# A change to a kernel

A Trainium2 kernel in Tile. Each change is traced through the code before it is run; then its result is given, and at the end why.

## The inputs

From the reference program:

~~~python
kernel_name = 'mk_conv_attn_hybrid_d2_conv_nchw256_60f345'
~~~

The reference program's inputs, by name, type and shape:

~~~text
x: float32 [1, 256, 64, 64]
L0_conv_Wq: float32 [256, 256]
L0_conv_Wk: float32 [256, 256]
L0_conv_Wv: float32 [256, 256]
L0_conv_Wout: float32 [256, 768]
L0_conv_bout: float32 [256]
L1_attn_Wq: float32 [256, 256]
L1_attn_bq: float32 [256]
L1_attn_Wk: float32 [256, 256]
L1_attn_bk: float32 [256]
L1_attn_Wv: float32 [256, 256]
L1_attn_bv: float32 [256]
L1_attn_W1: float32 [256, 256]
L1_attn_b1: float32 [256]
L1_attn_W2: float32 [256, 256]
L1_attn_b2: float32 [256]
L1_attn_g_ln: float32 [256]
L1_attn_beta_ln: float32 [256]
L1_attn_g_lnff: float32 [256]
L1_attn_beta_lnff: float32 [256]
L1_ffn_Wr: float32 [256, 8]
L1_ffn_br: float32 [8]
L1_ffn_W1: float32 [8, 256, 512]
L1_ffn_b1: float32 [8, 512]
L1_ffn_W2: float32 [8, 512, 256]
L1_ffn_b2: float32 [8, 256]
L1_ffn_gamma: float32 [256]
L1_ffn_beta: float32 [256]
~~~

## The kernel

This version passes the check below. Parts that the changes do not touch are left out, as marked.

~~~python
from contextlib import ExitStack
import numpy as np
import concourse.bass as bass
import concourse.tile as tile
from concourse import mybir
from concourse._compat import with_exitstack
from concourse.masks import make_identity
F32 = mybir.dt.float32
BF16 = mybir.dt.bfloat16
I32 = mybir.dt.int32
AF = mybir.ActivationFunctionType
ALU = mybir.AluOpType
AX = mybir.AxisListType
PSUM = bass.MemoryType.PSUM
P = 128
D = 256
DC = D // P
HW = 64
N = HW * HW
NT = N // P
NQ = N // 512
NE = 8
FF = 512
FC = FF // P
HALF = (8, 16, 32)
# ... lines 26 to 28 left out
def window_tables():
    p = np.arange(P)
    spread = np.zeros((32, 2, P), np.float32)
    for r in range(8):
        spread[r, 0] = p // 16 == r
        spread[r, 1] = p % 8 == r
# ... lines 35 to 38 left out
    out = [spread]
    ry = np.arange(8)
    for half in HALF:
        x = np.arange(2 * half + 15) - half + 1
        kx = np.arange(16)[:, None]
        inx = (x - kx >= 1 - half) & (x - kx <= half)
        ky = np.arange(8)[:, None]
        sides = [ky >= ry, np.ones((8, 8), bool), ky < ry]
        if half > 8:
            del sides[1]
        b = np.zeros((32, len(sides), 8, len(x)), np.float32)
        for s, iny in enumerate(sides):
            b[0:8, s] = np.where(iny, 0.0, BLOCKED)[:, :, None]
            b[8:24, s] = np.where(inx, 0.0, BLOCKED)[:, None, :]
        out.append(b)
    for half in HALF[1:]:
        n = half // 8
        b = np.zeros((32, 2, 16 * n, 8), np.float32)
        kx, rx = np.arange(8)[:, None], np.arange(8)[None]
        for s, inx in enumerate((kx >= rx, kx < rx)):
# ... lines 59 to 61 left out
        out.append(b)
    return [np.tile(o.reshape(32, -1), (4, 1)).reshape(P, *o.shape[1:]) for o in out]
def window_masks():
    return window_tables()
def columns(half, kb):
    return max(0, 16 * kb - half + 1), min(HW, 16 * kb + half + 16)
class Part:
    def __init__(self, wi, vertical, tile, side, r0, r1, c0, c1, b0, d0, group):
        self.wi, self.vertical, self.tile, self.side = wi, vertical, tile, side
        self.r0, self.r1, self.c0, self.c1 = r0, r1, c0, c1
        self.b0, self.d0 = b0, d0
        self.group = group
        self.size = (r1 - r0) * (c1 - c0)
    def split(self, rows):
        at = self.r0 + rows
        return (
            Part(self.wi, self.vertical, self.tile, self.side, self.r0, at, self.c0, self.c1, self.b0, self.d0, self.group),
            Part(self.wi, self.vertical, self.tile, self.side, at, self.r1, self.c0, self.c1, self.b0, self.d0, self.group),
        )
def packed(parts):
    out, room = [[]], 512
    parts = list(parts)
    while parts:
        part = parts.pop(0)
        if part.size <= room:
            out[-1].append(part)
            room -= part.size
            continue
        rows = room // (part.c1 - part.c0)
        if rows * (part.c1 - part.c0) >= 96:
            first, rest = part.split(rows)
            out[-1].append(first)
            parts.insert(0, rest)
        else:
            parts.insert(0, part)
        out.append([])
        room = 512
    return out
def beside(wi, X):
    n = HALF[wi] // 8
    for side, kX in ((0, X - n), (1, X + n)):
        if not 0 <= kX < 8:
            continue
        c0 = 8 * X + (1 if side and X - n >= 0 else 0)
        for m in range(4):
            lo, hi = max(0, 2 * m - n + 1), min(7, 2 * m + n) + 1
            yield Part(wi, True, (m, kX), side, 8 * lo, 8 * hi, c0, 8 * X + 8,
                       -8 * (2 * m - n + 1), -8 * X, (wi, X))
def above(wi, Y):
    half = HALF[wi]
    n = half // 8
    for side, kY in enumerate((Y - 1, Y, Y + 1) if n == 1 else (Y - n, Y + n)):
        if not 0 <= kY < 8:
            continue
        r0 = 8 * Y + (1 if kY > Y else 0)
        for m in range(4):
            c0, c1 = columns(half, m)
            yield Part(wi, False, (kY, m), side, r0, 8 * Y + 8, c0, c1, -8 * Y, -(16 * m - half + 1), (wi, Y))
@with_exitstack
def conv_attn_hybrid(ctx: ExitStack, tc: tile.TileContext, a, out):
    nc = tc.nc
    const = ctx.enter_context(tc.tile_pool(name="const", bufs=1))
    ident = const.tile([P, P], F32, name="ident")
    make_identity(nc, ident)
# ... lines 126 to 128 left out
    nc.vector.memset(eps5, 1e-5)
    tok = ctx.enter_context(tc.tile_pool(name="tok", bufs=1))
    t = tok.tile([P, NT, D], F32, name="t")
    window_attention(tc, a, t, eps5, ident)
    causal_attention(tc, a, t, ident, eps5, folded(tc, ctx, a, ident))
    experts(tc, a, t, out, ident, ones, eps5)
def window_attention(tc, a, t, eps5, ident):
    nc = tc.nc
# ... lines 137 to 156 stand in the diff
            nc.gpsimd.dma_start(out=s, in_=a[f"mask{i}"])
            tables.append(s)
        spread, biases, sides = tables[0], tables[1:4], [None] + tables[4:6]
        for i in range(NT):
            nc.sync.dma_start(out=t[:, i, :], in_=a["xT"][i * P : (i + 1) * P, :])
        bo = w.tile([P, D], F32, name="l0bo")
        nc.gpsimd.dma_start(out=bo, in_=a["L0_bout"].partition_broadcast(P))
        eps6 = w.tile([P, 1], F32, name="eps6")
        nc.vector.memset(eps6, 1e-6)
        def blocks(m, size, value):
            nc.gpsimd.memset(m, value)
            mv = m.rearrange("p (b s) -> p b s", s=size)
            nc.gpsimd.affine_select(
                out=mv, in_=mv, compare_op=ALU.is_ge, fill=0.0,
                base=0, pattern=[[-size, P // size], [0, size]], channel_multiplier=1,
            )
            nc.gpsimd.affine_select(
                out=mv, in_=mv, compare_op=ALU.is_ge, fill=0.0,
                base=size - 1, pattern=[[size, P // size], [0, size]], channel_multiplier=-1,
            )
        heads = w.tile([P, P], F32, name="heads")
# ... lines 178 to 183 stand in the diff
        spreadh = w.tile([P, P], F32, name="spreadh")
        pt = psum()
        wide = sm.tile([P, 4, 32], F32, name="wide", bufs=1)
        nc.vector.tensor_copy(wide, sums.unsqueeze(1).to_broadcast([P, 4, 32]))
        nc.tensor.transpose(pt[:, 0:P], wide.rearrange("p w j -> p (w j)"), ident)
        nc.vector.tensor_copy(spreadh, pt[:, 0:P])
        norm = []
        for c in range(DC):
            st = sm.tile([P, NQ, 6], F32, name="st")
            for j in range(NQ):
                nc.vector.bn_stats(out=st[:, j, :], in_=raws[j // 2][:, c, (j % 2) * 512 : (j % 2 + 1) * 512])
            mv = sm.tile([P, 2], F32, name="mv")
            nc.vector.bn_aggr(out=mv, in_=st)
            pm = psum()
            nc.tensor.matmul(pm[:, 0:1], lhsT=groups, rhs=mv[:, 0:1], start=True, stop=True)
            gm = w.tile([P, 1], F32, name=f"gm{c}")
            nc.vector.tensor_copy(gm, pm[:, 0:1])
            d2 = sm.tile([P, 1], F32, name="d2")
            nc.vector.tensor_sub(d2, mv[:, 0:1], gm)
            nc.vector.tensor_mul(d2, d2, d2)
            nc.vector.tensor_add(d2, d2, mv[:, 1:2])
            pv = psum()
            nc.tensor.matmul(pv[:, 0:1], lhsT=groups, rhs=d2, start=True, stop=True)
            rs = w.tile([P, 1], F32, name=f"rs{c}")
# ... lines 208 to 221 stand in the diff
    for name in ("Wq", "Wk", "Wv"):
        s = w.tile([P, DC, P], F32, name=f"l0{name}")
        nc.gpsimd.dma_start(out=s, in_=a["L0_" + name].rearrange("(c p) e -> p c e", p=P)[:, :, oc])
        ws.append(s)
    wq, wk, wv = ws
# ... lines 227 to 233 stand in the diff
    ikv = big.tile([P, 9, 9, 32], F32, name="ikv")
    counter = [0]
    def evacuate(dst, src):
        counter[0] += 1
        if counter[0] % 8 in (1, 3, 5, 6, 0):
# ... lines 239 to 557 stand in the diff
    return o
def statistics(nc, pool, src, mv):
    st = pool.tile([P, 6], F32, name="lnst", bufs=4)
    nc.vector.bn_stats(out=st, in_=src)
    nc.vector.bn_aggr(out=mv, in_=st)
def rsqrt(nc, var, eps):
    nc.scalar.activation(var, var, AF.Sqrt, bias=eps)
    nc.vector.reciprocal(var, var)
BIG = NT - 20
def folded(tc, ctx, a, ident):
    nc = tc.nc
    w = ctx.enter_context(tc.tile_pool(name="fold", bufs=1))
# ... lines 570 to 573 left out
    with ExitStack() as tmp:
        s = tmp.enter_context(tc.tile_pool(name="foldsm", bufs=1))
        ps = tmp.enter_context(tc.tile_pool(name="foldps", bufs=2, space=PSUM))
        wT = {}
        for name in ("Wq", "Wk"):
# ... lines 579 to 581 left out
            for e in range(DC):
                pt = ps.tile([P, D], F32, name="pf")
                for c in range(DC):
                    nc.tensor.transpose(pt[:, c * P : (c + 1) * P], src[:, c, e * P : (e + 1) * P], ident)
                nc.vector.tensor_copy(dst[:, e, :], pt)
# ... lines 587 to 593 left out
        for c in range(DC):
            pm = ps.tile([P, D], F32, name="pf")
# ... lines 596 to 617 left out
def causal_attention(tc, a, t, ident, eps5, fold):
    nc = tc.nc
    mm, mb, wvu, bvc = fold
    with ExitStack() as ctx:
        w = ctx.enter_context(tc.tile_pool(name="l1w", bufs=1))
        big = ctx.enter_context(tc.tile_pool(name="l1big", bufs=1))
        sm = ctx.enter_context(tc.tile_pool(name="l1sm", bufs=2))
        ps = ctx.enter_context(tc.tile_pool(name="l1ps", bufs=2, space=PSUM))
# ... lines 626 to 645 left out
        after = w.tile([NT, D + 1], F32, name="after")
        def tokens(g):
# ... lines 648 to 653 left out
            for c in range(DC):
                pt = ps.tile([P, 512], F32, name="pt")
# ... lines 656 to 660 left out
        def values(g):
            for j in range(4 * g, 4 * g + 4):
                pv = ps.tile([P, 512], F32, name="po")
                for c in range(DC):
                    nc.tensor.matmul(pv[:, 0 : D + 1], lhsT=xT[:, c, j * P : (j + 1) * P], rhs=wvu[:, c, :],
                                     start=(c == 0), stop=(c == DC - 1))
                nc.vector.tensor_add(v[:, j, 1:], pv[:, 0 : D + 1], bvc)
        def queries(g):
            qT = sm.tile([P, DC, 512], F32, name="qT", bufs=3)
            for e in range(DC):
                pp = ps.tile([P, 512], F32, name="pm")
# ... lines 672 to 677 left out
            sums = w.tile([P, DC, NT], F32, name="sums")
# ... lines 679 to 684 left out
            pv = ps.tile([P, 512], F32, name="po")
# ... lines 686 to 691 left out
        qTs, atts, ss = {}, {}, {}
# ... lines 693 to 730 left out
                pt = ps.tile([P, 512], F32, name="pt")
# ... lines 732 to 740 left out
            def add(at):
                if at == 0:
                    state["acc"] = ps.tile([P, 512], F32, name="po")
                acc, sT = state["acc"][:, 0 : D + 1], state.pop(at)
                for j, (b, m) in enumerate(groups[at]):
                    rhs = v[:, b // P, 0 : D + 1] if m == P else after
                    nc.tensor.matmul(acc, lhsT=sT[0:m, j * P : (j + 1) * P], rhs=rhs, start=(b == 0), stop=(m != P))
                if at == len(groups) - 1:
                    finish(acc)
            def finish(acc):
                if g not in atts:
                    atts[g] = (sm.tile([P, 4, D], F32, name="att", bufs=3), sm.tile([P, 4, 2], F32, name="mvs", bufs=3), [])
                att, mvs, done = atts[g]
                xn = normalised(nc, sm, t[:, i, :], stats[:, i, 0:1], stats[:, i, 1:2], "xn", 5)
                l = sm.tile([P, 1], F32, name="l")
                nc.vector.reciprocal(l, acc[:, 0:1])
                aj = att[:, i - 4 * g, :]
                nc.vector.scalar_tensor_tensor(aj, acc[:, 1:], l, xn, op0=ALU.mult, op1=ALU.add)
                statistics(nc, sm, aj, mvs[:, i - 4 * g, :])
                done.append(i)
                if len(done) == 4:
                    later.extend(layers(g))
# ... lines 763 to 770 left out
            def first():
                rsqrt(nc, mvs[:, :, 1], eps5)
                for j in range(4):
                    aj = att[:, j, :]
                    nc.vector.tensor_scalar(aj, aj, mvs[:, j, 0:1], mvs[:, j, 1:2], op0=ALU.subtract, op1=ALU.mult)
# ... lines 776 to 778 left out
                    pt = ps.tile([P, 512], F32, name="pt")
# ... lines 780 to 786 left out
                    pp = ps.tile([P, 512], F32, name="pm")
# ... lines 788 to 791 left out
            def last():
                y, hT = att, state["hT"]
                mvy = sm.tile([P, 4, 2], F32, name="mvy")
                for j in range(4):
                    py = ps.tile([P, 512], F32, name="pm")
                    for c in range(DC):
                        nc.tensor.matmul(py[:, 0:D], lhsT=hT[:, c, j * P : (j + 1) * P], rhs=wt["W2"][:, c, :],
                                         start=(c == 0), stop=(c == DC - 1))
                    nc.vector.tensor_add(y[:, j, :], py[:, 0:D], row["b2"])
                    statistics(nc, sm, y[:, j, :], mvy[:, j, :])
                rsqrt(nc, mvy[:, :, 1], eps5)
                for j in range(4):
                    yj, tj = y[:, j, :], t[:, 4 * g + j, :]
                    nc.vector.tensor_scalar(yj, yj, mvy[:, j, 0:1], mvy[:, j, 1:2], op0=ALU.subtract, op1=ALU.mult)
                    nc.gpsimd.tensor_mul(yj, yj, row["g_lnff"])
                    nc.gpsimd.tensor_add(tj, tj, row["beta_lnff"])
                    nc.gpsimd.tensor_add(tj, tj, yj)
            return [first, turn, hidden, last]
        later = []
        with tc.manual_schedule(engines={mybir.EngineType.PE}):
# ... lines 812 to 857 left out
    def rows(name, n=NE):
# ... lines 859 to 865 left out
    before = pool.tile([1, NE, NE], F32, name="before")
# ... lines 867 to 879 left out
        nc.vector.tensor_reduce(m, x, AX.X, ALU.max, negate=True)
        e, s = rows(name + "e", n), rows(name + "s", 1)
        nc.scalar.activation(e, x, AF.Exp, bias=m, accum_out=s)
# ... lines 883 to 907 left out
        for at, what in ((i, ei), (2 + i, rw)):
# ... lines 909 to 930 left out
def experts(tc, a, t, out, ident, ones, eps5):
    nc = tc.nc
    with ExitStack() as ctx:
        w = ctx.enter_context(tc.tile_pool(name="l2w", bufs=1))
        sm = ctx.enter_context(tc.tile_pool(name="l2sm", bufs=2))
        ps = ctx.enter_context(tc.tile_pool(name="l2ps", bufs=2, space=PSUM))
# ... lines 937 to 966 left out
                at = sm.tile([P, 1], F32, name="at")
# ... lines 968 to 1000 left out
                py = ps.tile([P, D], F32, name="py")
# ... lines 1002 to 1047 left out
~~~

## The check

Each version is built for the chip and then run in the instruction-level simulator with its race detector on. The run must end, and the outputs must be finite and agree with the reference within bounds. A version can fail by a data race, a semaphore race, a deadlock, NaN or inf, wrong values, a read of memory that it has not written, or a refusal by the build. The simulator fills memory that was never written with NaN and refuses most reads of bytes that still belong to an earlier tile. Tile gives a tile its slot at its first write; tiles of one tag take their slots in the order in which the code first writes them, while other ready work may be reordered; a deadlock over slots is found when the kernel is built.

## Change 1, to the kernel above

~~~diff
--- before.py
+++ after.py
@@ -137,20 +137,23 @@
     with ExitStack() as ctx:
         w = ctx.enter_context(tc.tile_pool(name="l0w", bufs=1))
         big = ctx.enter_context(tc.tile_pool(name="l0big", bufs=1))
-        work = ctx.enter_context(tc.tile_pool(name="l0work", bufs=4))
+        work = ctx.enter_context(tc.tile_pool(name="l0work", bufs=3))
         sm = ctx.enter_context(tc.tile_pool(name="l0sm", bufs=2))
         dram = ctx.enter_context(tc.tile_pool(name="l0dram", bufs=1, space=bass.MemoryType.DRAM))
         ps = ctx.enter_context(tc.tile_pool(name="l0ps", bufs=6, space=PSUM))
         po = ctx.enter_context(tc.tile_pool(name="l0po", bufs=2, space=PSUM))
         def psum():
             return ps.tile([P, 512], F32, name="ps", tag="ps")
-        def load(m):
-            raw = work.tile([P, DC, 1024], F32, name="raw", tag="work")
+        def load(m, raw=None):
+            if raw is None:
+                raw = work.tile([P, DC, 1024], F32, name="raw", tag="work")
             xv = a["x"].rearrange("(c p) n -> p c n", p=P)
             for c in range(DC):
                 (nc.sync, nc.scalar)[c].dma_start(out=raw[:, c, :], in_=xv[:, c, m * 1024 : (m + 1) * 1024])
             return raw
-        raws = [load(m) for m in range(4)]
+        vh = big.tile([P, 32, P], F32, name="vh")
+        raws = [load(m) for m in range(3)]
+        raws.append(load(3, vh.rearrange("p j e -> p (j e)")[:, 0:2048].rearrange("p (c n) -> p c n", c=DC)))
         tables = []
         for i, o in enumerate(window_tables()):
             s = w.tile(list(o.shape), BF16, name=f"table{i}")
@@ -178,6 +181,9 @@
         blocks(heads, 32, 1.0)
         groups = w.tile([P, P], F32, name="groups")
         blocks(groups, 8, 0.125)
+        going = w.tile([P, 8, HW + 1], BF16, name="going")
+        nc.vector.memset(going, 1.0)
+        nc.vector.memset(going[:, :, 0:1], 0.0)
         sums = w.tile([P, 32], F32, name="sums")
         nc.vector.memset(sums, 0.0)
         nc.vector.tensor_copy(sums[:, 0:4], heads.rearrange("p (h e) -> p h e", e=32)[:, :, 0])
@@ -208,14 +214,18 @@
             nc.scalar.activation(rs, pv[:, 0:1], AF.Sqrt, bias=eps5)
             nc.vector.reciprocal(rs, rs)
             norm.append((gm, rs))
+        late = []
         for hg in range(2):
             window_heads(tc, a, t, ident, hg, norm, raws if hg == 0 else None, load, psum,
-                         (w, big, work, sm, dram, po), (spread, biases, sides), (heads, sums, spreadh, eps6, bo))
-def window_heads(tc, a, t, ident, hg, norm, raws, load, psum, pools, tables, consts):
+                         (w, big, work, sm, dram, po), (spread, biases, sides),
+                         (heads, sums, spreadh, eps6, bo, going), late, vh if hg == 0 else None)
+        for f in late:
+            f()
+def window_heads(tc, a, t, ident, hg, norm, raws, load, psum, pools, tables, consts, late, vh):
     nc = tc.nc
     w, big, work, sm, dram, po = pools
     spread, biases, sides = tables
-    heads, sums, spreadh, eps6, bo = consts
+    heads, sums, spreadh, eps6, bo, going = consts
     oc = slice(hg * P, (hg + 1) * P)
     hss = [slice(32 * h, 32 * h + 32) for h in range(4)]
     ws = []
@@ -227,7 +237,9 @@
     wo = w.tile([P, 3, D], F32, name="l0wo")
     nc.gpsimd.dma_start(out=wo, in_=a["L0_Wout"].rearrange("(w g p) e -> g p w e", g=2, p=P)[hg])
     q = big.tile([P, HW, HW], F32, name="q")
-    k = big.tile([P, 5, 1024], F32, name="k")
+    k = big.tile([P, 4, 1024], F32, name="k")
+    if raws is None:
+        vh = big.tile([P, 32, P], F32, name="vh")
     vscratch = dram.tile([4, 8, P, P], F32, name="vscratch")
     oscratch = [None] + [dram.tile([8, P, 512], F32, name=f"oscratch{wi}") for wi in (1, 2)]
     ik = big.tile([P, HW + 1, HW + 1], F32, name="ik")
@@ -239,319 +251,325 @@
             nc.scalar.activation(dst, src, AF.Relu)
         else:
             nc.vector.tensor_scalar_max(dst, src, 0.0)
-    class Ring:
-        def __init__(self, v, first, last):
-            self.v, self.first, self.last, self.acc, self.waiting, self.left = v, first, last, {}, None, {}
-        def expect(self, lists):
-            for parts in lists:
-                for part in parts:
-                    self.left[part.group] = self.left.get(part.group, 0) + 1
-        def push(self, parts):
-            got = [psum() for _ in range(4)]
-            at, spots = 0, []
+    accs, left, state, ys, waiting = {}, {}, {}, {}, []
+    def expect(lists):
+        for parts in lists:
             for part in parts:
-                spots.append(slice(at, at + part.size))
-                at += part.size
-            def views(part, spot):
-                rows, cols = slice(part.r0, part.r1), slice(part.c0, part.c1)
-                table = (sides if part.vertical else biases)[part.wi]
-                bias = table[:, part.side, part.r0 + part.b0 : part.r1 + part.b0, part.c0 + part.d0 : part.c1 + part.d0]
-                a_, b_ = part.tile
-                slot, at = (a_, b_) if part.vertical else ((a_ // 2 + 4) % 5, 4 * (a_ % 2) + b_)
-                keys = k[:, slot, at * P : (at + 1) * P]
-                return bias, keys, q[:, rows, cols]
-            for i, (part, spot) in enumerate(zip(parts, spots)):
-                bias, _, _ = views(part, spot)
-                for h, hs in enumerate(hss):
+                left[part.group] = left.get(part.group, 0) + 1
+    def push(parts):
+        got = [psum() for _ in range(4)]
+        at, spots = 0, []
+        for part in parts:
+            spots.append(slice(at, at + part.size))
+            at += part.size
+        for i, (part, spot) in enumerate(zip(parts, spots)):
+            table = (sides if part.vertical else biases)[part.wi]
+            bias = table[:, part.side, part.r0 + part.b0 : part.r1 + part.b0, part.c0 + part.d0 : part.c1 + part.d0]
+            for h, hs in enumerate(hss):
+                nc.tensor.matmul(
+                    got[h][:, spot].rearrange("p (y x) -> p y x", y=part.r1 - part.r0),
+                    lhsT=spread[hs, int(part.vertical), :], rhs=bias[hs],
+                    start=(i == 0), stop=False, skip_group_check=True,
+                )
+        for i, (part, spot) in enumerate(zip(parts, spots)):
+            a_, b_ = part.tile
+            keys = k[:, a_, b_ * P : (b_ + 1) * P] if part.vertical else state["kh"][:, 4 * a_ + b_, :]
+            for h, hs in enumerate(hss):
+                nc.tensor.matmul(
+                    got[h][:, spot].rearrange("p (y x) -> p y x", y=part.r1 - part.r0),
+                    lhsT=keys[hs], rhs=q[hs, part.r0 : part.r1, part.c0 : part.c1],
+                    start=False, stop=(i == len(parts) - 1), skip_group_check=True,
+                )
+        pm = work.tile([P, 4, 512], F32, name="pm", tag="work")
+        for h in range(4):
+            evacuate(pm[:, h, 0:at], got[h][:, 0:at])
+        waiting.append((parts, spots, pm))
+        if len(waiting) > 1:
+            add()
+    def add():
+        parts, spots, pm = waiting.pop(0)
+        for part, spot in zip(parts, spots):
+            group = part.group
+            fresh = group not in accs
+            if fresh:
+                accs[group] = po.tile([P, 512], F32, name="acc")
+                if not part.vertical and part.wi:
+                    inside(group, accs[group])
+                    fresh = False
+            left[group] -= 1
+            a_, b_ = part.tile
+            for h, hs in enumerate(hss):
+                if part.vertical:
+                    out = accs[group].rearrange("p (y x) -> p y x", x=8)[
+                        hs, part.r0 : part.r1, part.c0 % 8 : part.c0 % 8 + part.c1 - part.c0]
+                    v = state["v"][:, 8 * a_ + b_, hs]
+                else:
+                    out = accs[group].rearrange("p (y x) -> p y x", x=HW)[
+                        hs, part.r0 % 8 : part.r0 % 8 + part.r1 - part.r0, part.c0 : part.c1]
+                    v = vh[:, 4 * a_ + b_, hs]
+                nc.tensor.matmul(
+                    out, lhsT=v, rhs=pm[:, h, spot].rearrange("p (y x) -> p y x", y=part.r1 - part.r0),
+                    start=fresh, stop=(left[group] == 0), skip_group_check=True,
+                )
+            if left[group] == 0:
+                (store if part.vertical else finish)(group, accs.pop(group))
+    def store(group, acc):
+        wi, X = group
+        o = two.tile([P, 512], F32, name="ov")
+        nc.scalar.copy(o, acc)
+        nc.sync.dma_start(out=oscratch[wi][X], in_=o)
+    def inside(group, acc):
+        wi, Y = group
+        for X in range(8):
+            for h, hs in enumerate(hss):
+                nc.tensor.matmul(
+                    acc.rearrange("p (y x) -> p y x", x=HW)[hs, :, 8 * X : 8 * X + 8],
+                    lhsT=state["bd"][wi][:, X, h, :], rhs=q[:, 8 * Y : 8 * Y + 8, 8 * X : 8 * X + 8],
+                    start=(X == 0), stop=False, skip_group_check=True,
+                )
+    def finish(group, acc):
+        wi, Y = group
+        o = sm.tile([P, 512], F32, name="y", bufs=4)
+        rn = state["rn"][wi]
+        if wi == 0:
+            nc.vector.tensor_mul(o, acc, rn)
+        else:
+            view = lambda s: s.rearrange("p (y b x) -> p y b x", b=8, x=8)
+            nc.vector.tensor_add(view(o), view(acc), state["ov"][wi].rearrange("p b (y x) -> p y b x", x=8))
+            nc.gpsimd.tensor_mul(o, o, rn)
+        ys[wi, Y] = o
+    def boxes(Y):
+        y0, out = 8 * Y, []
+        for wi, half in enumerate(HALF):
+            if y0 + half >= HW:
+                hi = ik[:, HW : HW + 1, :].to_broadcast([P, 8, HW + 1])
+            else:
+                hi = ik[:, y0 + half : y0 + half + 8, :]
+            rows = sm.tile([P, 8, HW + 1], F32, name="rows", bufs=1)
+            if y0 - half < 0:
+                nc.gpsimd.tensor_copy(rows, hi)
+            else:
+                nc.gpsimd.tensor_sub(rows, hi, ik[:, y0 - half : y0 - half + 8, :])
+            box = sm.tile([P, 8, HW], F32, name="box", bufs=3)
+            nc.gpsimd.tensor_copy(box[:, :, 0:half], rows[:, :, half : 2 * half])
+            if half < 32:
+                nc.gpsimd.tensor_sub(
+                    box[:, :, half : HW - half], rows[:, :, 2 * half : HW], rows[:, :, 0 : HW - 2 * half]
+                )
+            nc.gpsimd.tensor_sub(
+                box[:, :, HW - half :],
+                rows[:, :, HW : HW + 1].to_broadcast([P, 8, half]),
+                rows[:, :, HW - 2 * half : HW - half],
+            )
+            nc.gpsimd.tensor_mul(box, box, q[:, y0 : y0 + 8, :])
+            out.append(box)
+        return out
+    def norms(boxed):
+        pn = psum()
+        for wi, box in enumerate(boxed):
+            nc.tensor.matmul(pn[32 * wi : 32 * wi + 32, :], lhsT=sums, rhs=box.rearrange("p y x -> p (y x)"),
+                             start=True, stop=True, skip_group_check=True)
+        r = sm.tile([96, 512], F32, name="r", bufs=1)
+        nc.scalar.activation(r, pn[0:96, :], AF.Identity, bias=eps6[0:96, :])
+        for j in range(4):
+            nc.vector.reciprocal(r[:, j * P : (j + 1) * P], r[:, j * P : (j + 1) * P])
+        return r
+    def spread_norms(r):
+        rns = []
+        for wi in range(3):
+            pn = psum()
+            nc.tensor.matmul(pn, lhsT=spreadh[32 * wi : 32 * wi + 32, :], rhs=r[32 * wi : 32 * wi + 32, :],
+                             start=True, stop=True)
+            rn = state["h"].tile([P, 512], F32, name=f"rn{wi}")
+            nc.scalar.copy(rn, pn)
+            rns.append(rn)
+        return rns
+    def states(Y):
+        out = [None]
+        for wi in (1, 2):
+            n = HALF[wi] // 8
+            rows = state["h"].tile([P, 9, 32], F32, name="srows")
+            nc.vector.tensor_sub(rows, ikv[:, min(8, Y + n), :, :], ikv[:, max(0, Y - n + 1), :, :])
+            st = state["h"].tile([P, 8, 32], F32, name="st8")
+            if n == 2:
+                nc.vector.tensor_copy(st[:, 0, :], rows[:, 2, :])
+                nc.vector.tensor_sub(st[:, 1:7, :], rows[:, 3:9, :], rows[:, 0:6, :])
+                nc.vector.tensor_sub(st[:, 7, :], rows[:, 8, :], rows[:, 6, :])
+            else:
+                nc.vector.tensor_copy(st[:, 0:4, :], rows[:, 4:8, :])
+                nc.vector.tensor_sub(st[:, 4:8, :], rows[:, 8:9, :].to_broadcast([P, 4, 32]), rows[:, 1:5, :])
+            bd = state["h"].tile([P, 8, 4, 32], F32, name=f"bd{wi}")
+            for h in range(4):
+                nc.scalar.activation(bd[:, :, h, :], st, AF.Copy, scale=heads[:, 32 * h : 32 * h + 1])
+            out.append(bd)
+        return out
+    def convolve(Y):
+        for j in range(2):
+            pt = psum()
+            for i in range(2):
+                for n, wi in enumerate((2, 1, 0)):
                     nc.tensor.matmul(
-                        got[h][:, spot].rearrange("p (y x) -> p y x", y=part.r1 - part.r0),
-                        lhsT=spread[hs, int(part.vertical), :], rhs=bias[hs],
-                        start=(i == 0), stop=False, skip_group_check=True,
+                        pt[:, i * D : (i + 1) * D], lhsT=ys[wi, Y][:, (2 * j + i) * P : (2 * j + i + 1) * P],
+                        rhs=wo[:, n, :], start=(n == 0), stop=(n == 2),
                     )
-            for i, (part, spot) in enumerate(zip(parts, spots)):
-                _, keys, queries = views(part, spot)
-                for h, hs in enumerate(hss):
-                    nc.tensor.matmul(
-                        got[h][:, spot].rearrange("p (y x) -> p y x", y=part.r1 - part.r0),
-                        lhsT=keys[hs], rhs=queries[hs],
-                        start=False, stop=(i == len(parts) - 1), skip_group_check=True,
+            td = t[:, 4 * Y + 2 * j : 4 * Y + 2 * j + 2, :]
+            nc.vector.tensor_add(td, td, pt.rearrange("p (i d) -> p i d", i=2))
+    def project(g, m):
+        for w_ in (wk, wq):
+            for b in range(2):
+                pp = psum()
+                for c in range(DC):
+                    nc.tensor.matmul(pp, lhsT=w_[:, c, :], rhs=g[:, c, 512 * b : 512 * b + 512],
+                                     start=(c == 0), stop=(c == DC - 1))
+                if w_ is wk:
+                    nc.scalar.activation(k[:, m, 512 * b : 512 * b + 512], pp, AF.Sigmoid)
+                else:
+                    nc.scalar.activation(
+                        q[:, 16 * m : 16 * m + 16, 32 * b : 32 * b + 32].rearrange("p y (b x) -> p b y x", x=8),
+                        pp.rearrange("p (b y x) -> p b y x", y=16, x=8), AF.Sigmoid)
+        rows = ik[:, 1 + 16 * m : 17 + 16 * m, :]
+        nc.gpsimd.tensor_copy(rows[:, :, 1:].rearrange("p y (b x) -> p b y x", x=8),
+                              k[:, m, :].rearrange("p (b y x) -> p b y x", y=16, x=8))
+        for s in range(2):
+            flat = rows[:, 8 * s : 8 * s + 8, :].rearrange("p y x -> p (y x)")
+            nc.vector.tensor_tensor_scan(flat, going.rearrange("p y x -> p (y x)"), flat, 0.0, ALU.mult, ALU.add)
+    def values(g, m):
+        v = state["v"]
+        ss = sm.tile([P, 8, 4], F32, name="ss")
+        for b in range(2):
+            pv = psum()
+            for j in range(4):
+                X = 4 * b + j
+                for c in range(DC):
+                    nc.tensor.matmul(pv[:, j * P : (j + 1) * P], lhsT=g[:, c, X * P : (X + 1) * P],
+                                     rhs=wv[:, c, :], start=(c == 0), stop=(c == DC - 1))
+            ts = slice(8 * m + 4 * b, 8 * m + 4 * b + 4)
+            nc.scalar.copy(v[:, ts, :], pv.rearrange("p (j e) -> p j e", j=4))
+            sq = sm.tile([P, 4, P], F32, name="sq", tag="box", bufs=3)
+            nc.gpsimd.tensor_mul(sq, v[:, ts, :], v[:, ts, :])
+            nc.vector.tensor_reduce(
+                ss[:, 4 * b : 4 * b + 4, :].rearrange("p j h -> p (j h)"),
+                sq.rearrange("p j (h e) -> p (j h) e", e=32), AX.X, ALU.add,
+            )
+        nc.scalar.activation(ss, ss, AF.Sqrt)
+        nc.vector.tensor_scalar_max(ss, ss, 1e-12)
+        nc.vector.reciprocal(ss, ss)
+        vg = v[:, 8 * m : 8 * m + 8, :].rearrange("p j (h e) -> p (j h) e", e=32)
+        nc.vector.tensor_mul(vg, vg, ss.rearrange("p j h -> p (j h)").unsqueeze(2).to_broadcast([P, 32, 32]))
+        nc.sync.dma_start(out=vscratch[m].rearrange("b p e -> p b e"), in_=v[:, 8 * m : 8 * m + 8, :])
+        for Y in (2 * m, 2 * m + 1):
+            for b in range(2):
+                for y in range(8):
+                    nc.sync.dma_start(
+                        out=vh[16 * y + 8 * b : 16 * y + 8 * b + 8, 4 * Y : 4 * Y + 4, :],
+                        in_=vscratch[m].rearrange("(m b) (s y x) e -> b s y x m e", b=2, s=2, y=8)[b, Y % 2, y],
                     )
-            pm = work.tile([P, 4, 512], F32, name="pm", tag="work")
-            for h in range(4):
-                evacuate(pm[:, h, 0:at], got[h][:, 0:at])
-            waiting, self.waiting = self.waiting, (parts, spots, pm)
-            if waiting:
-                self.add(*waiting)
-        def flush(self):
-            if self.waiting:
-                self.add(*self.waiting)
-            self.waiting = None
-        def add(self, parts, spots, pm):
-            for part, spot in zip(parts, spots):
-                fresh = part.group not in self.acc
-                if fresh:
-                    self.acc[part.group] = po.tile([P, 512], F32, name="acc")
-                    fresh = not self.first(part.group, self.acc[part.group])
-                self.left[part.group] -= 1
-                acc = self.acc[part.group]
-                a_, b_ = part.tile
-                for h, hs in enumerate(hss):
-                    if part.vertical:
-                        out = acc.rearrange("p (y x) -> p y x", x=8)[
-                            hs, part.r0 : part.r1, part.c0 % 8 : part.c0 % 8 + part.c1 - part.c0]
-                        v = self.v[:, 8 * a_ + b_, hs]
-                    else:
-                        out = acc.rearrange("p (y x) -> p y x", x=HW)[
-                            hs, part.r0 % 8 : part.r0 % 8 + part.r1 - part.r0, part.c0 : part.c1]
-                        v = self.v[:, 4 * a_ + b_, hs]
-                    nc.tensor.matmul(
-                        out, lhsT=v,
-                        rhs=pm[:, h, spot].rearrange("p (y x) -> p y x", y=part.r1 - part.r0),
-                        start=fresh, stop=(self.left[part.group] == 0), skip_group_check=True,
-                    )
-                if self.left[part.group] == 0:
-                    self.last(part.group, self.acc.pop(part.group))
-    with ExitStack() as ctx:
-        once = ctx.enter_context(tc.tile_pool(name="l0v", bufs=1))
-        two = ctx.enter_context(tc.tile_pool(name="l0v2", bufs=2))
-        v = once.tile([P, 32, P], F32, name="v")
-        ss = once.tile([P, 32, 4], F32, name="ss")
-        with tc.manual_schedule(engines={mybir.EngineType.PE}):
-            for m in range(4):
-                raw = raws[m] if raws else load(m)
-                g = two.tile([P, DC, 1024], F32, name="g")
-                for c in range(DC):
-                    gm, rs = norm[c]
-                    for s in range(2):
-                        for b in range(2):
-                            nc.vector.tensor_scalar(
-                                g[:, c, :].rearrange("p (j b s y x) -> p s b j y x", j=4, b=2, s=2, y=8)[:, s, b],
-                                raw[:, c, :].rearrange("p (s j y b x) -> p s b j y x", s=2, j=4, y=8, b=2)[:, s, b],
-                                gm, rs, op0=ALU.subtract, op1=ALU.mult,
-                            )
-                for w_ in (wk, wq):
-                    for b in range(2):
-                        pp = psum()
-                        for c in range(DC):
-                            nc.tensor.matmul(pp, lhsT=w_[:, c, :], rhs=g[:, c, 512 * b : 512 * b + 512],
-                                             start=(c == 0), stop=(c == DC - 1))
-                        if w_ is wk:
-                            nc.scalar.activation(k[:, m, 512 * b : 512 * b + 512], pp, AF.Sigmoid)
-                        else:
-                            nc.scalar.activation(
-                                q[:, 16 * m : 16 * m + 16, 32 * b : 32 * b + 32].rearrange("p y (b x) -> p b y x", x=8),
-                                pp.rearrange("p (b y x) -> p b y x", y=16, x=8), AF.Sigmoid)
-                nc.gpsimd.tensor_copy(ik[:, 1 + 16 * m : 17 + 16 * m, 1:].rearrange("p y (b x) -> p b y x", x=8),
-                                      k[:, m, :].rearrange("p (b y x) -> p b y x", y=16, x=8))
-                for b in range(2):
-                    pv = psum()
-                    for j in range(4):
-                        X = 4 * b + j
-                        for c in range(DC):
-                            nc.tensor.matmul(pv[:, j * P : (j + 1) * P], lhsT=g[:, c, X * P : (X + 1) * P],
-                                             rhs=wv[:, c, :], start=(c == 0), stop=(c == DC - 1))
-                    ts = slice(8 * m + 4 * b, 8 * m + 4 * b + 4)
-                    nc.scalar.copy(v[:, ts, :], pv.rearrange("p (j e) -> p j e", j=4))
-                    sq = sm.tile([P, 4, P], F32, name="sq", tag="box")
-                    nc.gpsimd.tensor_mul(sq, v[:, ts, :], v[:, ts, :])
-                    nc.vector.tensor_reduce(
-                        ss[:, ts, :].rearrange("p j h -> p (j h)"),
-                        sq.rearrange("p j (h e) -> p (j h) e", e=32), AX.X, ALU.add,
-                    )
-            ssf = ss.rearrange("p j h -> p (j h)")
-            nc.scalar.activation(ssf, ssf, AF.Sqrt)
-            nc.vector.tensor_scalar_max(ssf, ssf, 1e-12)
-            nc.vector.reciprocal(ssf, ssf)
-            for m in range(4):
-                for b in range(2):
-                    ts = slice(8 * m + 4 * b, 8 * m + 4 * b + 4)
-                    vg = v[:, ts, :].rearrange("p j (h e) -> p (j h) e", e=32)
-                    rg = ss[:, ts, :].rearrange("p j h -> p (j h)")
-                    nc.vector.tensor_mul(vg, vg, rg.unsqueeze(2).to_broadcast([P, 16, 32]))
-                nc.sync.dma_start(out=vscratch[m].rearrange("b p e -> p b e"), in_=v[:, 8 * m : 8 * m + 8, :])
+    def turned(m):
+        kp = work.tile([P, 8, P], F32, name="kp", tag="work")
+        for b in range(2):
+            pk = psum()
+            for j in range(4):
+                X = 4 * b + j
+                nc.tensor.transpose(pk[:, j * P : (j + 1) * P], k[:, m, X * P : (X + 1) * P], ident)
+            (nc.scalar.copy, nc.vector.tensor_copy)[b](
+                kp[:, 4 * b : 4 * b + 4, :], pk.rearrange("p (j e) -> p j e", j=4))
+        return kp
+    def block_sums(kp, m):
+        halves = [psum() for _ in range(2)]
+        for X in range(8):
+            for s in range(2):
+                px = slice(64 * s, 64 * s + 64)
+                for hs in hss:
+                    nc.tensor.matmul(halves[s][hs, 32 * X : 32 * X + 32], lhsT=kp[px, X, hs],
+                                     rhs=state["v"][px, 8 * m + X, hs], start=True, stop=True, skip_group_check=True)
+        for s in range(2):
+            (nc.scalar.copy, nc.vector.tensor_copy)[s](
+                ikv[:, 1 + 2 * m + s, 1:, :], halves[s][:, 0:256].rearrange("p (b e) -> p b e", e=32))
+    with tc.manual_schedule(engines={mybir.EngineType.PE}), ExitStack() as keys:
+        with ExitStack() as vctx:
+            once = vctx.enter_context(tc.tile_pool(name="l0v", bufs=1, side="right", reuse_waits="tile"))
+            two = vctx.enter_context(tc.tile_pool(name="l0v2", bufs=2, side="right", reuse_waits="tile"))
+            state["v"] = once.tile([P, 32, P], F32, name="v")
+            nc.gpsimd.memset(ik[:, 0, :], 0.0)
+            nc.gpsimd.memset(ik[:, 1:, 0:1], 0.0)
             nc.gpsimd.memset(ikv[:, 0, :, :], 0.0)
             nc.gpsimd.memset(ikv[:, 1:, 0, :], 0.0)
-            for m in range(4):
-                kp = work.tile([P, 8, P], F32, name="kp", tag="work")
-                for b in range(2):
-                    pk = psum()
-                    for j in range(4):
-                        X = 4 * b + j
-                        nc.tensor.transpose(pk[:, j * P : (j + 1) * P],
-                                            k[:, m, X * P : (X + 1) * P], ident)
-                    (nc.scalar.copy, nc.vector.tensor_copy)[b](
-                        kp[:, 4 * b : 4 * b + 4, :], pk.rearrange("p (j e) -> p j e", j=4))
-                halves = [psum() for _ in range(2)]
-                for X in range(8):
-                    for s in range(2):
-                        px = slice(64 * s, 64 * s + 64)
-                        for hs in hss:
-                            nc.tensor.matmul(halves[s][hs, 32 * X : 32 * X + 32], lhsT=kp[px, X, hs],
-                                             rhs=v[px, 8 * m + X, hs], start=True, stop=True, skip_group_check=True)
-                for s in range(2):
-                    (nc.scalar.copy, nc.vector.tensor_copy)[s](
-                        ikv[:, 1 + 2 * m + s, 1:, :], halves[s][:, 0:256].rearrange("p (b e) -> p b e", e=32))
+            with ExitStack() as gctx:
+                gp = gctx.enter_context(tc.tile_pool(name="l0g", bufs=2, reuse_waits="tile"))
+                for m in range(4):
+                    raw = raws[m] if raws else load(m)
+                    g = gp.tile([P, DC, 1024], F32, name="g")
+                    for c in range(DC):
+                        gm, rs = norm[c]
+                        for s in range(2):
+                            for b in range(2):
+                                nc.vector.tensor_scalar(
+                                    g[:, c, :].rearrange("p (j b s y x) -> p s b j y x", j=4, b=2, s=2, y=8)[:, s, b],
+                                    raw[:, c, :].rearrange("p (s j y b x) -> p s b j y x", s=2, j=4, y=8, b=2)[:, s, b],
+                                    gm, rs, op0=ALU.subtract, op1=ALU.mult,
+                                )
+                    project(g, m)
+                    values(g, m)
+                    if m == 0:
+                        while late:
+                            late.pop(0)()
+                    if m:
+                        block_sums(kp, m - 1)
+                    kp = turned(m)
+            kh = state["kh"] = keys.enter_context(tc.tile_pool(name="l0kh", bufs=1, reuse_waits="tile")).tile(
+                [P, 32, P], F32, name="kh")
+            lists = packed(part for X in range(8) for wi in (1, 2) for part in beside(wi, X))
+            expect(lists)
+            push(lists[0])
+            block_sums(kp, 3)
             for i in range(2, 9):
                 nc.gpsimd.tensor_add(ikv[:, 1:, i, :], ikv[:, 1:, i, :], ikv[:, 1:, i - 1, :])
             for i in range(2, 9):
                 nc.gpsimd.tensor_add(ikv[:, i, :, :], ikv[:, i, :, :], ikv[:, i - 1, :, :])
-            nc.gpsimd.memset(ik[:, 0, :], 0.0)
-            nc.gpsimd.memset(ik[:, 1:, 0:1], 0.0)
             for i in range(2, HW + 1):
                 nc.gpsimd.tensor_add(ik[:, i, 1:], ik[:, i, 1:], ik[:, i - 1, 1:])
-            for i in range(2, HW + 1):
-                nc.gpsimd.tensor_add(ik[:, 1:, i : i + 1], ik[:, 1:, i : i + 1], ik[:, 1:, i - 1 : i])
-            def store(group, acc):
-                wi, X = group
-                o = two.tile([P, 512], F32, name="ov")
-                nc.scalar.copy(o, acc)
-                nc.sync.dma_start(out=oscratch[wi][X], in_=o)
-            ring = Ring(v, lambda group, acc: False, store)
-            lists = packed(part for X in range(8) for wi in (1, 2) for part in beside(wi, X))
-            ring.expect(lists)
-            for parts in lists:
-                ring.push(parts)
-            ring.flush()
+            boxed = boxes(0)
             for m in range(4):
                 for s in range(2):
                     for b in range(2):
-                        (nc.vector.tensor_copy, nc.scalar.copy)[b](
-                            k[:, (m + 4) % 5, :].rearrange("p (s j y b x) -> p s b j y x", s=2, j=4, y=8, b=2)[:, s, b],
+                        nc.gpsimd.tensor_copy(
+                            kh[:, 8 * m : 8 * m + 8, :].rearrange(
+                                "p (s j) (y b x) -> p s b j y x", s=2, y=8, b=2)[:, s, b],
                             k[:, m, :].rearrange("p (j b s y x) -> p s b j y x", j=4, b=2, s=2, y=8)[:, s, b],
                         )
-    with ExitStack() as ctx:
-        once = ctx.enter_context(tc.tile_pool(name="l0h", bufs=1))
-        two = ctx.enter_context(tc.tile_pool(name="l0h2", bufs=2))
-        v = once.tile([P, 32, P], F32, name="vh")
+            for i, parts in enumerate(lists[1:]):
+                push(parts)
+                if i == len(lists) - 4:
+                    r = norms(boxed)
+            lists = [packed(part for wi in range(3) for part in above(wi, Y)) for Y in range(8)]
+            for each in lists:
+                expect(each)
+            push(lists[0][0])
+        h = state["h"] = keys.enter_context(tc.tile_pool(name="l0h", bufs=1, side="right", reuse_waits="tile"))
         for Y in range(8):
-            for b in range(2):
-                for y in range(8):
-                    nc.sync.dma_start(
-                        out=v[16 * y + 8 * b : 16 * y + 8 * b + 8, 4 * Y : 4 * Y + 4, :],
-                        in_=vscratch[Y // 2].rearrange("(m b) (s y x) e -> b s y x m e", b=2, s=2, y=8)[b, Y % 2, y],
-                    )
-        def norms(Y):
-            y0 = 8 * Y
-            pn = psum()
-            for wi, half in enumerate(HALF):
-                if y0 + half >= HW:
-                    hi = ik[:, HW : HW + 1, :].to_broadcast([P, 8, HW + 1])
-                else:
-                    hi = ik[:, y0 + half : y0 + half + 8, :]
-                rows = sm.tile([P, 8, HW + 1], F32, name="rows", bufs=1)
-                if y0 - half < 0:
-                    nc.gpsimd.tensor_copy(rows, hi)
-                else:
-                    nc.gpsimd.tensor_sub(rows, hi, ik[:, y0 - half : y0 - half + 8, :])
-                box = sm.tile([P, 8, HW], F32, name="box", tag="box")
-                nc.gpsimd.tensor_copy(box[:, :, 0:half], rows[:, :, half : 2 * half])
-                if half < 32:
-                    nc.gpsimd.tensor_sub(
-                        box[:, :, half : HW - half], rows[:, :, 2 * half : HW], rows[:, :, 0 : HW - 2 * half]
-                    )
-                nc.gpsimd.tensor_sub(
-                    box[:, :, HW - half :],
-                    rows[:, :, HW : HW + 1].to_broadcast([P, 8, half]),
-                    rows[:, :, HW - 2 * half : HW - half],
-                )
-                nc.gpsimd.tensor_mul(box, box, q[:, y0 : y0 + 8, :])
-                nc.tensor.matmul(pn[32 * wi : 32 * wi + 32, :], lhsT=sums, rhs=box.rearrange("p y x -> p (y x)"),
-                                 start=True, stop=True, skip_group_check=True)
-            r = sm.tile([96, 512], F32, name="r", bufs=1)
-            nc.scalar.activation(r, pn[0:96, :], AF.Identity, bias=eps6[0:96, :])
-            nc.vector.reciprocal(r, r)
-            return r
-        def spread_norms(r):
-            rns = []
-            for wi in range(3):
-                pn = psum()
-                nc.tensor.matmul(pn, lhsT=spreadh[32 * wi : 32 * wi + 32, :], rhs=r[32 * wi : 32 * wi + 32, :],
-                                 start=True, stop=True)
-                rn = two.tile([P, 512], F32, name=f"rn{wi}", bufs=1)
-                nc.scalar.copy(rn, pn)
-                rns.append(rn)
-            return rns
-        def states(Y):
-            out = [None]
+            if Y < 7:
+                boxed = boxes(Y + 1)
+            if hg == 0:
+                td = t[:, 4 * Y : 4 * Y + 4, :]
+                nc.gpsimd.tensor_add(td, td, bo.unsqueeze(1).to_broadcast([P, 4, D]))
+            ov = [None]
             for wi in (1, 2):
-                n = HALF[wi] // 8
-                rows = two.tile([P, 9, 32], F32, name="srows", bufs=1)
-                nc.vector.tensor_sub(rows, ikv[:, min(8, Y + n), :, :], ikv[:, max(0, Y - n + 1), :, :])
-                st = two.tile([P, 8, 32], F32, name="st8", bufs=1)
-                if n == 2:
-                    nc.vector.tensor_copy(st[:, 0, :], rows[:, 2, :])
-                    nc.vector.tensor_sub(st[:, 1:7, :], rows[:, 3:9, :], rows[:, 0:6, :])
-                    nc.vector.tensor_sub(st[:, 7, :], rows[:, 8, :], rows[:, 6, :])
-                else:
-                    nc.vector.tensor_copy(st[:, 0:4, :], rows[:, 4:8, :])
-                    nc.vector.tensor_sub(st[:, 4:8, :], rows[:, 8:9, :].to_broadcast([P, 4, 32]), rows[:, 1:5, :])
-                bd = two.tile([P, 8, 4, 32], F32, name=f"bd{wi}", bufs=1)
-                for h, hs in enumerate(hss):
-                    nc.vector.tensor_mul(
-                        bd[:, :, h, :], st, heads[:, hs].unsqueeze(1).to_broadcast([P, 8, 32]))
-                out.append(bd)
-            return out
-        state = {}
-        def first(group, acc):
-            wi, Y = group
-            if wi == 0:
-                return False
-            for X in range(8):
-                for h, hs in enumerate(hss):
-                    nc.tensor.matmul(
-                        acc.rearrange("p (y x) -> p y x", x=HW)[hs, :, 8 * X : 8 * X + 8],
-                        lhsT=state["bd"][wi][:, X, h, :], rhs=q[:, 8 * Y : 8 * Y + 8, 8 * X : 8 * X + 8],
-                        start=(X == 0), stop=False, skip_group_check=True,
-                    )
-            return True
-        ys = {}
-        def last(group, acc):
-            wi, Y = group
-            o = two.tile([P, 512], F32, name=f"y{wi}")
-            rn = state["rn"][wi]
-            if wi == 0:
-                nc.vector.tensor_mul(o, acc, rn)
-            else:
-                view = lambda s: s.rearrange("p (y b x) -> p y b x", b=8, x=8)
-                nc.vector.tensor_add(view(o), view(acc), state["ov"][wi].rearrange("p b (y x) -> p y b x", x=8))
-                nc.gpsimd.tensor_mul(o, o, rn)
-            ys[wi, Y] = o
-        def out(Y):
-            for j in range(2):
-                pt = psum()
-                for i in range(2):
-                    for n, wi in enumerate((2, 1, 0)):
-                        nc.tensor.matmul(
-                            pt[:, i * D : (i + 1) * D], lhsT=ys[wi, Y][:, (2 * j + i) * P : (2 * j + i + 1) * P],
-                            rhs=wo[:, n, :], start=(n == 0), stop=(n == 2),
-                        )
-                td = t[:, 4 * Y + 2 * j : 4 * Y + 2 * j + 2, :]
-                nc.vector.tensor_add(td, td, pt.rearrange("p (i d) -> p i d", i=2))
-        with tc.manual_schedule(engines={mybir.EngineType.PE}):
-            ring = Ring(v, first, last)
-            r = norms(0)
-            for Y in range(8):
-                if hg == 0:
-                    td = t[:, 4 * Y : 4 * Y + 4, :]
-                    nc.gpsimd.tensor_add(td, td, bo.unsqueeze(1).to_broadcast([P, 4, D]))
-                ov = [None]
-                for wi in (1, 2):
-                    o = two.tile([P, 8, HW], F32, name=f"ov{wi}", bufs=1)
-                    nc.sync.dma_start(out=o, in_=oscratch[wi].rearrange("b p (y x) -> y p b x", x=HW)[Y])
-                    ov.append(o)
-                bd = states(Y)
-                lists = packed(part for wi in range(3) for part in above(wi, Y))
-                ring.expect(lists)
-                for i, parts in enumerate(lists):
-                    ring.push(parts)
-                    if i == 0:
-                        state.update(bd=bd, ov=ov, rn=spread_norms(r))
-                    if i == 3 and Y:
-                        out(Y - 1)
-                    if i == len(lists) - 5 and Y < 7:
-                        r = norms(Y + 1)
-            ring.flush()
-            out(7)
+                o = h.tile([P, 8, HW], F32, name=f"ov{wi}")
+                nc.sync.dma_start(out=o, in_=oscratch[wi].rearrange("b p (y x) -> y p b x", x=HW)[Y])
+                ov.append(o)
+            bd = states(Y)
+            for i, parts in enumerate(lists[Y]):
+                if (Y, i) != (0, 0):
+                    push(parts)
+                if i == 1:
+                    state.update(bd=bd, ov=ov, rn=spread_norms(r))
+                if i == 3 and Y:
+                    convolve(Y - 1)
+                if i == len(lists[Y]) - 3 and Y < 7:
+                    r = norms(boxed)
+        while waiting:
+            add()
+    late.append(lambda: convolve(7))
 def normalised(nc, pool, src, mean, rstd, name, bufs=None):
     o = pool.tile([P, D], F32, name=name, bufs=bufs)
     nc.vector.tensor_scalar(o, src, mean, rstd, op0=ALU.subtract, op1=ALU.mult)
~~~

### Trace

1. The hunks, in order.
 - Pools and loading: `work` goes from 4 to 3 slots, `load` may take a destination, and `vh` [P,32,128] F32 is made early in `big`. `raws[3]` becomes a view of it.
 - Constants: `going` BF16 [P,8,65] is new in `w`.
 - Head loop: a `late` list carries a closure across head groups, and `vh` is passed for hg 0.
 - `k` shrinks from 5 to 4 planes; hg 1 makes its own `vh`.
 - The body: `Ring` becomes functions. Per-m `project`, `values`, `turned` and `block_sums` replace the phases, scans replace column adds, `kh` holds the reordered keys, and new pools use `side` and `reuse_waits`. `convolve(7)` is deferred.

2. Slots of tag `work`. hg 0 writes raw0, raw1, raw2, then kp0, kp1, kp2, kp3. Does kp0 find a slot? `turned(0)` follows the normalisation of raw0, the last reader of that slot, so yes. kp1 takes raw1's slot and kp2 takes raw2's. kp3 takes kp0's, last read by `block_sums(kp, 0)` at m=1. In hg 1 the order is raw0, kp0, raw1, kp1, raw2, kp2; raw2 can take raw1's slot, freed by the normalisation at m=1. With pm tiles at most one is waiting beside the current one. No cycle.

3. SBUF bytes per partition, since the total looks near the limit.
 - `t` 32768.
 - `w`: tables 512+1488+1504+2528+1024+2048 = 9104; bo 1024, eps6 32, heads/groups/spreadh 1536, sums 128, gm/rs 128, going 1040, three weights 3072, wo 3072; together 19136.
 - `big`: q 16384, k 16384, ik 16900, ikv 10368, vh 16384; about 76448 padded.
 - `work` 24576.
 - `sm`: wide 512, st 384, mv and d2 128, y 8192, rows 2080, box 6144, r 2048, ss 256; 19744.
 The sum is 172672. The m loop adds v 16384, ov 4096 and two g 16384, giving 209536. The last phase adds kh 16384 and h: rn 6144, ov 4096, srows 1152, st8 1024, bd 8192, giving 209664. Const adds ident 512 and small tiles, some in left-out lines. The usable space is about 208 KiB, by the Trainium skill's page on SBUF, so roughly 2 to 3 KB remain.

4. The scan. `going` is 1 with column 0 at 0. Each scan covers 8 rows of 65, i.e. 520 elements, with state = going*state + data. Who writes column 0 before it is read? `nc.gpsimd.memset(ik[:, 1:, 0:1], 0.0)` precedes the m loop in program order and Tile carries the dependency. The state resets to 0 at each row start; the row adds over i=2..64 then finish the integral image. All operands are SBUF on VectorE. Closed.

5. Deferred `convolve(7)`. hg 1 makes a new `l0wo` in a one-slot tag while hg 0's is still to be read by the closure. Does the new weight DMA block its own release? It waits for `convolve(7)`, which sits on PE after `project(g, 0)` and `values(g, 0)`. Those use wq, wk and wv, not wo, and the new wo is first read in hg 1's `convolve(0)`, after it. Other ready gpsimd work may pass the DMA. The three y tiles stay live in four slots, and hg 1 writes new ones only later. No cycle.

6. Order of state in the last phase. `push(lists[0][0])` runs inside `vctx` and its `add()` consumes the last vertical pack, which needs `state["v"]`; that pool is still open. `state.update(...)` comes at i=1. Does any add need rn, ov or bd earlier? Group (0, Y) at Y=0 has 872 + 763 = 1635 columns, so pack 0 does not end it, and wi=0 calls no `inside`. At Y>0, i=0 adds the last pack of Y-1 with the old state. Correct. At Y=7, wi=0 holds 1744 columns, four packs, so at i=3 at most one y of the new Y has joined three old ones: four slots suffice.

7. PSUM. `ps` 6 plus `po` 2 is eight banks, unchanged. In `add` the head matmuls share a bank through distinct 32-partition quadrants; in `push` each head has its own tile, and `start=(i == 0)` is applied once per tile. `inside` starts at X=0, then later matmuls accumulate with `fresh = False`. Nothing is cleared midway.

8. `raws[3]` against `vh`. The view is `vh.rearrange("p j e -> p (j e)")[:, 0:2048]` split `(c n)`: c=0 lies on floats 0..1023, i.e. j 0..7, and c=1 on 1024..2047, i.e. j 8..15. Its readers are bn_stats, before the head loop, and the m=3 normalisation `raw[:, c, :]`. Does anything write those floats between the two?

9. `values(g, m)` ends with DMAs to `vh[16 * y + 8 * b : ..., 4 * Y : 4 * Y + 4, :]` for Y in (2m, 2m+1). With b 0..1 and y 0..7 all 128 partitions are written.
 - m=0: Y=0,1, so j 0..7: the whole of raws[3] c=0.
 - m=1: Y=2,3, so j 8..15: the whole of c=1.
 - m=2: j 16..23, outside the view.
 - m=3: the normalisation reads `raws[3]`, then its own values write j 24..31.
 Could the m=3 read be served before the overwrite? The normalisation is written inside `for m in range(4)`, after `values(g, 0)` and `values(g, 1)`. Both names reach one tile, so Tile orders the read after those writes. That removes any race, and fixes the content: g for m=3 is made from normalised v vectors, not from x. The bytes are written and belong to the same tile, so no unwritten read and no NaN arises.

10. Reach of the damage. In hg 0, q, k and v of image rows 48..63, 1024 of 4096 tokens, come from the wrong data. They enter k, q, ik, ikv, vh and the attention of every window that touches them, and `convolve` adds the result into `t`. hg 1 calls `load(m)` into `work`, so it is clean. Group statistics were taken earlier and stay right. The residual in `t` is loaded separately, so the error is diluted by x, and the bounds are not printed; the later routing to experts can amplify small shifts.

11. Weighing. Slots, space, scan, deferral and state order close. The overwritten `raws[3]` is met on every schedule and yields finite data: the forecast is wrong values. What remains in doubt is whether the diluted error stays within the bounds.

Verdict before the run: it gives wrong values (chance of passing: 8 in 100).

### Result

The version produced NaN or inf.

~~~text
NonfiniteError: oscratch2_231 has 8192 nan elements, 12.5%
~~~

## Trying a fix

8192 at 12.5% means 65536 elements: one `[P, 8, HW]` read of `oscratch[2]`, with one of eight X planes NaN. `beside` and `above` both key groups `(wi, index)`, and the change merged the two rings' counts into one `left`. `expect(each)` runs while the last vertical pack still waits. That pack (at most 512 columns; group (2, 7) has 1536) belongs to (2, 7), whose count then includes horizontal parts, misses zero, and `store` never writes plane 7. Step 6 missed this. The repair can count horizontal parts after `push(lists[0][0])` has added that pack; swapping the calls needs no new keys. Steps 8 to 10 found a separate fault: `vh` overwrites `raws[3]`. Postponing the `vh` DMAs to m=3 keeps the space saving.

~~~diff
--- before.py
+++ after.py
@@ -458,10 +458,10 @@
         nc.vector.tensor_mul(vg, vg, ss.rearrange("p j h -> p (j h)").unsqueeze(2).to_broadcast([P, 32, 32]))
         nc.sync.dma_start(out=vscratch[m].rearrange("b p e -> p b e"), in_=v[:, 8 * m : 8 * m + 8, :])
-        for Y in (2 * m, 2 * m + 1):
+        for Y in range(8) if m == 3 else ():
             for b in range(2):
                 for y in range(8):
                     nc.sync.dma_start(
                         out=vh[16 * y + 8 * b : 16 * y + 8 * b + 8, 4 * Y : 4 * Y + 4, :],
-                        in_=vscratch[m].rearrange("(m b) (s y x) e -> b s y x m e", b=2, s=2, y=8)[b, Y % 2, y],
+                        in_=vscratch[Y // 2].rearrange("(m b) (s y x) e -> b s y x m e", b=2, s=2, y=8)[b, Y % 2, y],
                     )
     def turned(m):
@@ -543,7 +543,7 @@
                     r = norms(boxed)
             lists = [packed(part for wi in range(3) for part in above(wi, Y)) for Y in range(8)]
+            push(lists[0][0])
             for each in lists:
                 expect(each)
-            push(lists[0][0])
         h = state["h"] = keys.enter_context(tc.tile_pool(name="l0h", bufs=1, side="right", reuse_waits="tile"))
         for Y in range(8):
~~~

Group (2, 7) now reaches zero inside that push, while pool `two` is open, so plane 7 is written and its accumulator freed. Horizontal counts exist before the first horizontal `add`. All 128 `vh` DMAs follow the m=3 normalisation in program order, and `vscratch[Y // 2]` names the same data as before. No space is added. The main risk is a fault in the last phase or in hg 1 that the NaN hid. Chance of passing: 80 in 100.

The patched version passed the check.

The run confirms the two hunks together: the check passes (not run on a chip). The swap cures the reported fault; the vertical count closes before horizontal counts arrive. The second hunk was not tested alone, so the harm from `raws[3]` rests on the code. It gives up the `vh` DMAs of m=0 to 2 beside the m loop, in hg 1 too, where `load(m)` uses `work` and no delay is needed.

## Why change 1 failed

A group is stored only when its own count reaches 0, so a count kept under one key may serve one pass at a time. The rule is in the code, at `if left[group] == 0:`. Before the change each pass had its own `Ring`, with its own `left` and `acc`, and `ring.flush()` emptied the waiting pack before the second pass counted anything.

For `vh` the rule is that the bytes which a borrowed destination lends may not be overwritten before their last read. Tile orders the accesses as the code writes them; it does not keep an older value for a later reader. Before the change all four raws had their own slots in `work`.

A chip would be harmed too: it would load stale DRAM, and the horizontal group (2, 7) would skip `inside` and accumulate onto the vertical sums. Not run.

The trace in hindsight. The forecast expected a failure, but of the wrong kind. Step 6 went wrong: it traced `push(lists[0][0])` and noted that "its `add()` consumes the last vertical pack, which needs `state["v"]`", but tested only the buffer, not the counter. Comparing the tuples `(wi, X)` and `(wi, Y)`, and noting that `expect(each)` already runs before that `add()`, would have shown `left` above 0. Group (1, 7) is followed by all the columns of (2, 7), so it closes earlier; only (2, 7) is caught.

Step 7 followed the `start` flags and not the keys: this group's horizontal pass finds its key in `accs` and never calls `inside`. Step 11 carried the miss on when it listed state order among the points that close.

Steps 8 to 10 describe a real second fault by the code, and the patched version mends it in its own hunk. The NaN came first, so no run shows whether that overwrite alone would leave the bounds, the doubt that step 11 left open.

To carry over. When per-pass objects are merged into shared dictionaries and the flush between passes is dropped, compare the keys of both passes and follow the counter of the item still waiting at the boundary.
